# FFN intermediate residual split shared between GpSimd and the Vector engine, with the attention tail and decode schedule rearranged around it

A Trainium2 kernel in raw Bass, reviewed for correctness before it was run.

## The reference

~~~python
import numpy as np
import jax
import jax.numpy as jnp
def _softmax(x, axis=-1):
    return jax.nn.softmax(x, axis=axis)
def _gelu(x):
    return jax.nn.gelu(x, approximate=True)
def _silu(x):
    return jax.nn.silu(x)
def _sigmoid(x):
    return jax.nn.sigmoid(x)
def _layernorm(x, axis=-1, eps=1e-05):
    m = jnp.mean(x, axis=axis, keepdims=True)
    v = jnp.var(x, axis=axis, keepdims=True)
    return (x - m) / jnp.sqrt(v + eps)
def _scatter_add(tgt, idx, src, axis=0):
    return tgt.at[idx].add(src)
def _segment_sum(src, seg, n):
    return jax.ops.segment_sum(src, seg, n)
kernel_name = 'mk_adaln_d1_jaxref_r8_cd9d0f'
def setup_inputs(seed: int=0):
    np.random.seed(seed)
    _w = jnp.asarray
    def _L0_attn_setup():
        import jax, jax.numpy as jnp
        import numpy as np
        B, T, D_MODEL = (4, 512, 256)
        D_LATENT = 64
        D_COMP = 32
        THETA = 10000.0
        LN_EPS = 1e-05
        def _rope_tables(seq_len: int, dim: int):
            inv_freq = 1.0 / THETA ** (jnp.arange(0, dim, 2, dtype=jnp.float32) / dim)
            freqs = jnp.arange(seq_len, dtype=jnp.float32)[:, None] * inv_freq[None, :]
            cos = jnp.concatenate([jnp.cos(freqs), jnp.cos(freqs)], axis=-1)
            sin = jnp.concatenate([jnp.sin(freqs), jnp.sin(freqs)], axis=-1)
            return (cos, sin)
        def _rotate_half(x):
            x1, x2 = jnp.split(x, 2, axis=-1)
            return jnp.concatenate([-x2, x1], axis=-1)
        key = jax.random.key(seed)
        ks = jax.random.split(key, 8)
        s = 0.02
        return {'x': jax.random.normal(ks[0], (B, T, D_MODEL), dtype=jnp.float32), 'W_to_kv': jax.random.normal(ks[1], (D_LATENT, D_MODEL), dtype=jnp.float32) * s, 'W_compress': jax.random.normal(ks[2], (D_COMP, D_LATENT), dtype=jnp.float32) * s, 'ln_gamma': jnp.ones((D_COMP,), dtype=jnp.float32), 'ln_beta': jnp.zeros((D_COMP,), dtype=jnp.float32), 'W_q_comp': jax.random.normal(ks[3], (D_COMP, D_COMP), dtype=jnp.float32) * s, 'W_kv_comp': jax.random.normal(ks[4], (2 * D_COMP, D_COMP), dtype=jnp.float32) * s, 'W_comp2lat': jax.random.normal(ks[5], (D_LATENT, D_COMP), dtype=jnp.float32) * s, 'W_out_res': jnp.zeros((D_MODEL, D_LATENT), dtype=jnp.float32), 'b_out_res': jnp.zeros((D_MODEL,), dtype=jnp.float32)}
    _L0_attn_in = _L0_attn_setup()
    def _L0_ffn_setup():
        import jax, jax.numpy as jnp
        import numpy as np
        BLOCK_SIZE = 32
        HIDDEN_SIZE = 256
        MLP_DIM = 2048
        NVFP4_LUT = jnp.array([0.0, 0.5, 1.0, 1.5, 2.0, 3.0, 4.0, 6.0, 0.0, -0.5, -1.0, -1.5, -2.0, -3.0, -4.0, -6.0], dtype=jnp.float32)
        def dequant_nvfp4(W_packed, scales, block=BLOCK_SIZE):
            N = W_packed.shape[0]
            low = W_packed & 15
            high = W_packed >> 4 & 15
            idx = jnp.stack([low, high], axis=-1).reshape(N, -1)
            vals = NVFP4_LUT[idx]
            K = vals.shape[1]
            vals = vals.reshape(N, K // block, block) * scales[:, :, None]
            return vals.reshape(N, K)
        key = jax.random.key(seed)
        ks = jax.random.split(key, 7)
        x = jax.random.normal(ks[0], (4, 32, HIDDEN_SIZE), dtype=jnp.float32)
        gate_W_packed = jax.random.randint(ks[1], (MLP_DIM, HIDDEN_SIZE // 2), 0, 32, dtype=jnp.int32)
        gate_scales = jax.random.uniform(ks[2], (MLP_DIM, HIDDEN_SIZE // BLOCK_SIZE), dtype=jnp.float32) * 0.1 + 0.001
        up_W_packed = jax.random.randint(ks[3], (MLP_DIM, HIDDEN_SIZE // 2), 0, 32, dtype=jnp.int32)
        up_scales = jax.random.uniform(ks[4], (MLP_DIM, HIDDEN_SIZE // BLOCK_SIZE), dtype=jnp.float32) * 0.1 + 0.001
        down_W_packed = jax.random.randint(ks[5], (HIDDEN_SIZE, MLP_DIM // 2), 0, 32, dtype=jnp.int32)
        down_scales = jax.random.uniform(ks[6], (HIDDEN_SIZE, MLP_DIM // BLOCK_SIZE), dtype=jnp.float32) * 0.1 + 0.001
        return {'x': x, 'gate_W_packed': gate_W_packed, 'gate_scales': gate_scales, 'up_W_packed': up_W_packed, 'up_scales': up_scales, 'down_W_packed': down_W_packed, 'down_scales': down_scales}
    _L0_ffn_in = _L0_ffn_setup()
    _L0_c = _w((lambda *s: np.random.randn(*s).astype(np.float32) * 0.05)(1, 256))
    _L0_wmod = _w((lambda *s: np.random.randn(*s).astype(np.float32) * 0.05)(256, 6 * 256) * 256 ** (-0.5))
    _d = {'L0_attn_x': _L0_attn_in['x'], 'L0_attn_W_to_kv': _L0_attn_in['W_to_kv'], 'L0_attn_W_compress': _L0_attn_in['W_compress'], 'L0_attn_ln_gamma': _L0_attn_in['ln_gamma'], 'L0_attn_ln_beta': _L0_attn_in['ln_beta'], 'L0_attn_W_q_comp': _L0_attn_in['W_q_comp'], 'L0_attn_W_kv_comp': _L0_attn_in['W_kv_comp'], 'L0_attn_W_comp2lat': _L0_attn_in['W_comp2lat'], 'L0_attn_W_out_res': _L0_attn_in['W_out_res'], 'L0_attn_b_out_res': _L0_attn_in['b_out_res'], 'L0_ffn_gate_W_packed': _L0_ffn_in['gate_W_packed'], 'L0_ffn_gate_scales': _L0_ffn_in['gate_scales'], 'L0_ffn_up_W_packed': _L0_ffn_in['up_W_packed'], 'L0_ffn_up_scales': _L0_ffn_in['up_scales'], 'L0_ffn_down_W_packed': _L0_ffn_in['down_W_packed'], 'L0_ffn_down_scales': _L0_ffn_in['down_scales'], 'L0_c': _L0_c, 'L0_wmod': _L0_wmod}
    _x0 = _d['L0_attn_x']
    _d['L0_attn_x'] = jax.random.normal(jax.random.fold_in(jax.random.key(seed), 1), (1, 1024, 256), dtype=_x0.dtype)
    del _x0
    return _d
def reference(L0_attn_x, L0_attn_W_to_kv, L0_attn_W_compress, L0_attn_ln_gamma, L0_attn_ln_beta, L0_attn_W_q_comp, L0_attn_W_kv_comp, L0_attn_W_comp2lat, L0_attn_W_out_res, L0_attn_b_out_res, L0_ffn_gate_W_packed, L0_ffn_gate_scales, L0_ffn_up_W_packed, L0_ffn_up_scales, L0_ffn_down_W_packed, L0_ffn_down_scales, L0_c, L0_wmod):
    def _L0_attn_ref(x, W_to_kv, W_compress, ln_gamma, ln_beta, W_q_comp, W_kv_comp, W_comp2lat, W_out_res, b_out_res):
        import jax, jax.numpy as jnp
        import numpy as np
        B, T, D_MODEL = (4, 512, 256)
        D_LATENT = 64
        D_COMP = 32
        THETA = 10000.0
        LN_EPS = 1e-05
        def _rope_tables(seq_len: int, dim: int):
            inv_freq = 1.0 / THETA ** (jnp.arange(0, dim, 2, dtype=jnp.float32) / dim)
            freqs = jnp.arange(seq_len, dtype=jnp.float32)[:, None] * inv_freq[None, :]
            cos = jnp.concatenate([jnp.cos(freqs), jnp.cos(freqs)], axis=-1)
            sin = jnp.concatenate([jnp.sin(freqs), jnp.sin(freqs)], axis=-1)
            return (cos, sin)
        def _rotate_half(x):
            x1, x2 = jnp.split(x, 2, axis=-1)
            return jnp.concatenate([-x2, x1], axis=-1)
        Bx, Tx, _ = x.shape
        dc = W_compress.shape[0]
        kv_latent = x @ W_to_kv.T
        c = kv_latent @ W_compress.T
        mu = jnp.mean(c, axis=-1, keepdims=True)
        var = jnp.mean((c - mu) ** 2, axis=-1, keepdims=True)
        ch = (c - mu) * jax.lax.rsqrt(var + LN_EPS) * ln_gamma + ln_beta
        q = ch @ W_q_comp.T
        kv = ch @ W_kv_comp.T
        k, v = jnp.split(kv, 2, axis=-1)
        cos, sin = _rope_tables(Tx, dc)
        q = q * cos + _rotate_half(q) * sin
        k = k * cos + _rotate_half(k) * sin
        scale = 1.0 / jnp.sqrt(jnp.float32(dc))
        scores = jnp.einsum('btd,bsd->bts', q, k) * scale
        causal = jnp.tril(jnp.ones((Tx, Tx), dtype=bool))
        scores = jnp.where(causal[None], scores, jnp.float32(-1e+30))
        attn = jax.nn.softmax(scores, axis=-1)
        o = jnp.einsum('bts,bsd->btd', attn, v)
        z = o @ W_comp2lat.T
        out = z @ W_to_kv + z @ W_out_res.T + b_out_res
        return out
    def _L0_ffn_ref(x, gate_W_packed, gate_scales, up_W_packed, up_scales, down_W_packed, down_scales):
        import jax, jax.numpy as jnp
        import numpy as np
        BLOCK_SIZE = 32
        HIDDEN_SIZE = 256
        MLP_DIM = 2048
        NVFP4_LUT = jnp.array([0.0, 0.5, 1.0, 1.5, 2.0, 3.0, 4.0, 6.0, 0.0, -0.5, -1.0, -1.5, -2.0, -3.0, -4.0, -6.0], dtype=jnp.float32)
        def dequant_nvfp4(W_packed, scales, block=BLOCK_SIZE):
            N = W_packed.shape[0]
            low = W_packed & 15
            high = W_packed >> 4 & 15
            idx = jnp.stack([low, high], axis=-1).reshape(N, -1)
            vals = NVFP4_LUT[idx]
            K = vals.shape[1]
            vals = vals.reshape(N, K // block, block) * scales[:, :, None]
            return vals.reshape(N, K)
        B, S, H = x.shape
        xt = x.reshape(B * S, H)
        Wg = dequant_nvfp4(gate_W_packed, gate_scales)
        Wu = dequant_nvfp4(up_W_packed, up_scales)
        Wd = dequant_nvfp4(down_W_packed, down_scales)
        gate = jnp.einsum('th,nh->tn', xt, Wg)
        up = jnp.einsum('th,nh->tn', xt, Wu)
        gelu = jnp.tanh(0.7978845608028654 * (gate + 0.044715 * gate ** 3)) * gate * 0.5 + gate * 0.5
        inter = gelu * up
        out = jnp.einsum('tn,hn->th', inter, Wd)
        return out.reshape(B, S, H)
    x = L0_attn_x
    mod = (_silu(L0_c) @ L0_wmod).reshape(L0_c.shape[0], 6, 1, -1)
    sa, ca, ga, sb, cb, gb = (mod[:, 0], mod[:, 1], mod[:, 2], mod[:, 3], mod[:, 4], mod[:, 5])
    ga = (2 * (ga >= 0) - 1) * jnp.maximum(jnp.abs(ga), 0.25)
    gb = (2 * (gb >= 0) - 1) * jnp.maximum(jnp.abs(gb), 0.25)
    h = _layernorm(x, axis=-1) * (1 + ca) + sa
    x = x + ga * _L0_attn_ref(h, L0_attn_W_to_kv, L0_attn_W_compress, L0_attn_ln_gamma, L0_attn_ln_beta, L0_attn_W_q_comp, L0_attn_W_kv_comp, L0_attn_W_comp2lat, L0_attn_W_out_res, L0_attn_b_out_res)
    h = _layernorm(x, axis=-1) * (1 + cb) + sb
    x = x + gb * _L0_ffn_ref(h, L0_ffn_gate_W_packed, L0_ffn_gate_scales, L0_ffn_up_W_packed, L0_ffn_up_scales, L0_ffn_down_W_packed, L0_ffn_down_scales)
    return x
_drawn_inputs = setup_inputs
def setup_inputs(seed=0):
    import zlib
    import numpy as np
    out = dict(_drawn_inputs(seed))
    spreads = {'L0_attn_ln_gamma': (1.0, 0.6),
     'L0_attn_ln_beta': (0.0, 0.8),
     'L0_attn_W_out_res': (0.0, 0.8),
     'L0_attn_b_out_res': (0.0, 0.267)}
    factors = {'L0_attn_W_to_kv': 8.0,
     'L0_attn_W_compress': 8.0,
     'L0_attn_W_q_comp': 8.0,
     'L0_attn_W_kv_comp': 8.0,
     'L0_attn_W_comp2lat': 8.0}
    for name, (base, spread) in spreads.items():
        noise = np.random.default_rng([zlib.crc32(name.encode()), seed]).standard_normal(out[name].shape)
        drawn = base * np.exp(spread * noise) if base else spread * noise
        out[name] = jnp.asarray(drawn.astype(out[name].dtype))
    for name, factor in factors.items():
        out[name] = (out[name] * factor).astype(out[name].dtype)
    return out
~~~

## The kernel before

This version passed the check below.

Parts that the change does not touch are left out, as marked.

~~~python
from contextlib import ExitStack
import numpy as np
import concourse.bass as bass
from concourse import mybir
from concourse.alu_op_type import AluOpType as ALU
ACT = mybir.ActivationFunctionType
AX_X = mybir.AxisListType.X
F32 = mybir.dt.float32
F32R = mybir.dt.float32r
F16 = mybir.dt.float16
BF16 = mybir.dt.bfloat16
I32 = mybir.dt.int32
P = 128
T, D = 1024, 256
DLAT, DC = 64, 32
FF = 2048
TILES = T // P
HALF = 512
HT = HALF // P
KT = D // P
GROUPS = FF // (2 * P)
UNITS = 2 * GROUPS
WORDS = 3 * 2 * P
BLOCK = 32
REP = BLOCK // 2
EPS = 1e-5
SCALE = float(1.0 / np.sqrt(np.float32(DC)))
RSQRT_SEED = float(0x5F3759DF)
FP16_BIAS = 2.0 ** 14
C_ID, C_SELQ, C_SELK, C_MASK, C_MASKT, C_QM = 0, P, 2 * P, 3 * P, 4 * P, 5 * P
C_KM, C_OM, C_WM, C_N = C_QM + 1, C_QM + 2, C_QM + 3, C_QM + 4
A_KV, A_OUT, A_LAT, A_CMP, A_N = 0, D, 2 * D, 2 * D + 4 * DC, 2 * D + 5 * DC
QK = 3 * DC
OW = D + 2
B_QK, B_V, B_GAMMA, B_BETA, B_N = 0, 4 * DC, 5 * DC, 5 * DC + 1, 5 * DC + 2
SA, CA, GA, SB, CB, GB = range(6)
M_SA, M_CA, M_SB, M_CB, M_GB = 0, 2, 4, 6, 8
RING = 3
N_LN1, N_LNC, N_LN2 = 0, 2, 4
DECODE_STEPS = 7
EARLY = 2
STEPS_AT_START = 11
H0_BLOCK = 5
H1_UNIT = 12
def build_block(nc, x, wmod, c_col, attn64, attn32, b_out, consts, rope, packed, scales, out):
    with ExitStack() as ctx:
        def sb(name, shape, dt=F32):
            return ctx.enter_context(nc.sbuf_tensor(name, shape, dt))
        def sem(name):
            return ctx.enter_context(nc.semaphore(name))
        ps = ctx.enter_context(nc.psum_tensor("ps", [P, 8, 512], F32))
        flat = ps[:].rearrange("p b n -> p (b n)")
        MODA_B, GA_B, WC_B, WO_B = 4, 5, 6, 7
        GATE, UP, YT, OUT = 0, 1, 2, 4
        xres = sb("xres", [P, TILES, D])
        wmod_sb = sb("wmod_sb", [P, KT, 6 * D])
        c_sb = sb("c_sb", [P, KT])
        a64 = sb("a64", [DLAT, A_N])
        a32 = sb("a32", [DC, B_N])
        bout_sb = sb("bout_sb", [P, D])
        cst = sb("cst", [P, C_N])
        rope_sb = sb("rope_sb", [P, T])
        wbuf = sb("wbuf", [P, GROUPS, 2, WORDS])
        identb = sb("identb", [P, P], BF16)
        maskb = sb("maskb", [P, 2, P], BF16)
        idle = sb("idle", [P, 512], BF16)
        silu_t = sb("silu_t", [P, 3, KT])
        silu = sb("silu", [P, KT])
        mods = sb("mods", [P, 10])
        ga_t = sb("ga_t", [P, 2, D])
        ga_b = sb("ga_b", [P, D])
        gab = sb("gab", [P, D])
        gb_t = sb("gb_t", [P, 2, KT])
        wsum = sb("wsum", [DLAT, D])
        wo = sb("wo", [P, D])
        wo_hi = sb("wo_hi", [P, D], F32R)
        WOS = sb("WOS", [P, OW], F32R)
# ... lines 78 to 94 left out
        QS = sb("QS", [P, 2, HALF], F32R)
        KS = sb("KS", [P, T], F32R)
        VS = sb("VS", [P, TILES, 2, P], F32R)
# ... lines 98 to 100 left out
        PF = sb("PF", [P, RING, HALF])
        PH = sb("PH", [P, RING, HALF], F32R)
        PL = sb("PL", [P, RING, HALF], F32R)
        o_hi = sb("o_hi", [P, HALF], F32R)
        OS = sb("OS", [P, HALF], F32R)
        H = sb("H", [P, 2, 2, 2, HALF], F32R)
        dec_a = sb("dec_a", [P, WORDS], I32)
        dec_b = sb("dec_b", [P, WORDS], I32)
        WS = sb("WS", [P, 2, 2, 2, 3, 2 * P], F32R)
        wmod_flat = wmod_sb[:].rearrange("p k n -> p (k n)")
        gel = wmod_flat[:, 0:2 * HALF].rearrange("p (b n) -> p b n", b=2)
        inter = wmod_flat[:, 2 * HALF:4 * HALF].rearrange("p (b n) -> p b n", b=2)
        yT = wmod_flat[:, 4 * HALF:6 * HALF].rearrange("p (b n) -> p b n", b=2)
        IS = sb("IS", [P, 2, 2, HALF], F32R)
# ... lines 115 to 117 left out
        wmod_in = [sem("wmod_in0"), sem("wmod_in1")]
        grp_in = [sem(f"grp_in{g}") for g in range(GROUPS)]
        out_done = sem("out_done")
        chain = sem("chain")
# ... lines 122 to 164 left out
        p_hi = sem("p_hi")
        p_lo = sem("p_lo")
        pv_done = sem("pv_done")
        o_hi_ready = sem("o_hi_ready")
        o_ready = sem("o_ready")
        ao_done = sem("ao_done")
        x1_ready = sem("x1_ready")
        h_full = sem("h_full")
        h_hi = sem("h_hi")
        h_lo = sem("h_lo")
        dec_done = sem("dec_done")
        wgu_hi, wgu_lo, wd_hi, wd_lo = sem("wgu_hi"), sem("wgu_lo"), sem("wd_hi"), sem("wd_lo")
        gate_done, up_done, down_done = sem("gate_done"), sem("up_done"), sem("down_done")
        gelu_done, inter_done, i_hi, i_lo = sem("gelu_done"), sem("inter_done"), sem("i_hi"), sem("i_lo")
        yt_ready, y_done, y_ready = sem("yt_ready"), sem("y_done"), sem("y_ready")
        x_d = x[0].rearrange("(i p) d -> p i d", p=P)
        out_d = out[0].rearrange("(i p) d -> p i d", p=P)
        wmod_d = wmod.rearrange("(k p) n -> p k n", p=P)
        def bank(b, n=512, p0=0, p1=P):
            return ps[p0:p1, b, 0:n]
        def wgroup(g):
            return wbuf[:, g].rearrange("p e (m n) -> p e m n", m=3)
        def pieces(h):
            return [(j, c0, min(c0 + 512, P * (HT * h + j + 1)))
                    for j in range(HT) for c0 in range(0, P * (HT * h + j + 1), 512)]
        def first_col(h, b):
            return max(0, P * (b - HT * h))
        def blocks(h):
            return [(b, b + HT * h) for b in range(HT * (h + 1))]
        def all_blocks(h):
            return sum(len(blocks(g)) for g in range(h + 1))
        def v_views(h):
            v_ps = bank(4 * h + 1, HT * DC).rearrange("p (j d) -> p j d", j=HT).unsqueeze(2).to_broadcast([P, HT, 3, DC])
            return v_ps, [VS[:, HT * h:HT * (h + 1), a, 0:QK].rearrange("p j (r d) -> p j r d", r=3) for a in range(2)]
        def unit_banks(n):
            return (YT, YT + 1) if isinstance(n, int) and n == 1 else (GATE, UP)
        block = ctx.enter_context(nc.Block())
        @block.sync
        def _(sp):
            sp.dma_start(xres[:, 0:HT, :], x_d[:, 0:HT, :]).then_inc(x_in[0], 16)
            sp.dma_start(cst[:], consts).then_inc(cst_in, 16)
            sp.dma_start(wmod_sb[:, :, 0:2 * D], wmod_d[:, :, 0:2 * D]).then_inc(wmod_in[0], 16)
            sp.dma_start(xres[:, HT:, :], x_d[:, HT:, :]).then_inc(x_in[1], 16)
            sp.dma_start(wmod_sb[:, :, 2 * D:], wmod_d[:, :, 2 * D:]).then_inc(wmod_in[1], 16)
            sp.dma_start(rope_sb[:], rope).then_inc(rope_in, 16)
            for g in range(GROUPS):
                sp.dma_start(wbuf[:, g, 0, :].bitcast(I32), packed[g]).then_inc(grp_in[g], 16)
                sp.dma_start(wbuf[:, g, 1, :],
                             scales[g].unsqueeze(1).to_broadcast([P // REP, REP, WORDS])
                             ).then_inc(grp_in[g], 16)
            for h in range(2):
                sp.wait_ge(y_ready, h + 1)
                sp.dma_start(out_d[:, HT * h:HT * (h + 1), :], xres[:, HT * h:HT * (h + 1), :]).then_inc(out_done, 16)
            sp.wait_ge(out_done, 32)
        @block.scalar
        def _(act):
            act.dma_start(c_sb[:], c_col).then_inc(c_in, 16)
            act.dma_start(a64[:], attn64).then_inc(a64_in, 16)
            act.dma_start(a32[:], attn32).then_inc(a32_in, 16)
            act.dma_start(bout_sb[:], b_out.unsqueeze(0).to_broadcast([P, D])).then_inc(bout_in, 16)
            act.wait_ge(c_in, 16)
            act.activation(silu_t[:, 0, :], c_sb[:], ACT.Exp, scale=-1.0).then_inc(silu_exp, 1)
            def norm1_out(h):
                act.wait_ge(t1_done, h + 1)
                if h == 1:
                    act.wait_ge(c_done, 1)
                for k in range(KT):
                    act.activation(xnT[:, k, :], bank(4 * h + k), ACT.Copy).then_inc(t1_ready, 1)
            def qk_high(h):
# ... lines 234 to 245 left out
            def exps(h, first, last):
                for b, k in blocks(h)[first:last]:
# ... lines 248 to 254 left out
                    act.activation(PH[:, k % RING, c0:], src, ACT.Exp, scale=SCALE).then_inc(p_hi, 1)
            def out_high(h):
                act.wait_ge(pv_done, all_blocks(h))
                if h == 1:
                    act.wait_ge(o_ready, 1)
                act.activation(o_hi[:], bank(4 * h + 3), ACT.Copy).then_inc(o_hi_ready, 1)
            def stage_h(h, parts):
# ... lines 262 to 269 left out
                for e in parts:
                    act.wait_ge(h_full, 2 * h + e + 1)
                    act.activation(H[:, h, 0, e, :], hfull[:, e, :], ACT.Copy).then_inc(h_hi, 1)
            def split_gu(G, g, static=True):
                if static and G < GROUPS:
                    act.wait_ge(dec_done, G + 1)
                if not static or G >= 2:
# ... lines 277 to 279 left out
                act.activation(WS[:, par, 0, :, 0:2, :], src[:, :, 0:2, :], ACT.Copy).then_inc(wgu_hi, 1)
            def split_d(G, g, static=True):
                if not static or G >= 2:
                    act.wait_ge(down_done, 2 * G - 2)
                par = G % 2 if static else g[1]
                src = wgroup(g if static else g[0])
                act.activation(WS[:, par, 0, :, 2, :], src[:, :, 2, :], ACT.Copy).then_inc(wd_hi, 1)
            def gelu(n, b, later=True):
                act.wait_ge(gate_done, n + 1)
                if later:
                    act.wait_ge(inter_done, n - 1)
                act.activation(gel[:, b, :], bank(unit_banks(n)[0]), ACT.Gelu_apprx_tanh).then_inc(gelu_done, 1)
            def inter_hi(n, b, later=True):
                act.wait_ge(inter_done, n + 1)
                if later:
                    act.wait_ge(down_done, n - 1)
                act.activation(IS[:, b, 0, :], inter[:, b, :], ACT.Copy).then_inc(i_hi, 1)
            norm1_out(0)
            v_high(0)
            norm1_out(1)
            qk_high(0)
            max_rows(0)
            split_gu(0, 0)
            split_d(0, 0)
            exps(0, 0, 2)
            v_high(1)
            exps(0, 2, HT)
            out_high(0)
            qk_high(1)
            split_gu(1, 1)
            split_d(1, 1)
            max_rows(1)
            exps(1, 0, H0_BLOCK)
            stage_h(0, (0, 1))
            exps(1, H0_BLOCK, 2 * HT)
            out_high(1)
            for n in range(UNITS + 2):
                G = n // 2 + 1
                if n % 2 == 0 and G > 1:
                    split_gu(G, G % GROUPS)
                gelu(n, n % 2, n >= 2)
                inter_hi(n, n % 2, n >= 2)
                if n % 2 and G > 1:
                    split_d(G, G % GROUPS)
                if n in (H1_UNIT, H1_UNIT + 1):
                    stage_h(1, (n - H1_UNIT,))
            with act.Fori(0, 3) as it:
                for j in range(4):
                    k = 2 + j // 2
                    if j % 2 == 0:
                        split_gu(2 * it + (GROUPS + k), (2 * it + k, k % 2), static=False)
                    n = 4 * it + (UNITS + 2 + j)
                    gelu(n, j % 2)
                    inter_hi(n, j % 2)
                    if j % 2:
                        split_d(2 * it + (GROUPS + k), (2 * it + k, k % 2), static=False)
            for n in range(2 * UNITS - 2, 2 * UNITS):
                gelu(n, n % 2)
                inter_hi(n, n % 2)
        @block.gpsimd
        def _(pool):
            pool.memset(idle[:], 0.0).then_inc(idle_ready, 1)
            for q, (dst, value) in enumerate(((power[:], -0.5), (KS[QK:P, :].bitcast(F32), 1.0),
                                              (VS[:, :, 0, QK:P].bitcast(F32), 1.0), (VS[:, :, 1, QK:P].bitcast(F32), 0.0),
                                              (WOS[:, D:OW].bitcast(F32), 0.0),
                                              (WOS[QK:P, D:D + 1].bitcast(F32), 2.0 / DC))):
                if q:
                    pool.wait_ge(ones_ready, q)
                pool.memset(dst, value).then_inc(ones_ready, 1)
            pool.wait_ge(ones_ready, 6)
            def rsqrt(k):
                pool.wait_ge(var_ready[k], 1)
                pool.tensor_tensor(rstd[:, k, :], var[:, k, :], power[:], ALU.pow).then_inc(rstd_ready[k], 1)
            def add_bias(h):
                pool.wait_ge(gab_ready, 1)
                pool.wait_ge(x1n_ready, HT * (h + 1))
                for j in range(HT):
                    xt = xres[:, HT * h + j, :]
                    last = pool.tensor_tensor(xt, xt, gab[:], ALU.add)
                last.then_inc(xres_ready, 1)
            pool.wait_ge(a64_in, 16)
            pool.tensor_tensor(wsum[:], a64[:, A_KV:A_KV + D], a64[:, A_OUT:A_OUT + D], ALU.add).then_inc(wsum_ready, 1)
            rsqrt(N_LN1)
            pool.wait_ge(cst_in, 16)
            pool.tensor_copy(identb[:], ident).then_inc(bf_ready, 1)
            pool.tensor_copy(maskb[:].rearrange("p m n -> p (m n)"), cst[:, C_MASK:C_MASK + 2 * P]).then_inc(bf_ready, 1)
            rsqrt(N_LN1 + 1)
            rsqrt(N_LNC)
            add_bias(0)
            rsqrt(N_LNC + 1)
            add_bias(1)
            def low_gu(G, par, g):
                pool.wait_ge(wgu_hi, G + 1)
                pool.tensor_tensor(WS[:, par, 1, :, 0:2, :], wgroup(g)[:, :, 0:2, :],
                                   WS[:, par, 0, :, 0:2, :].bitcast(F32), ALU.subtract).then_inc(wgu_lo, 1)
            def low_d(G, par, g):
                pool.wait_ge(wd_hi, G + 1)
                pool.tensor_tensor(WS[:, par, 1, :, 2, :], wgroup(g)[:, :, 2, :],
                                   WS[:, par, 0, :, 2, :].bitcast(F32), ALU.subtract).then_inc(wd_lo, 1)
            for G in range(GROUPS):
                if G == 2:
                    rsqrt(N_LN2)
                low_gu(G, G % 2, G)
                if G == 2:
                    rsqrt(N_LN2 + 1)
                low_d(G, G % 2, G)
            with pool.Fori(0, GROUPS // 2) as it:
                for par in range(2):
                    low_gu(2 * it + (GROUPS + par), par, 2 * it + par)
                    low_d(2 * it + (GROUPS + par), par, 2 * it + par)
        @block.vector
        def _(dve):
            steps = [0]
            def link(ins):
                steps[0] += 1
                ins.then_inc(chain, 1)
                dve.wait_ge(chain, steps[0])
            def layer_stats(h, k):
                tiles = range(HT * h, HT * (h + 1))
                for i in tiles:
                    dve.bn_stats(stats[:, i, :], xres[:, i, :]).then_inc(chain, 1)
                    steps[0] += 1
                dve.wait_ge(chain, steps[0])
                for i in tiles:
                    dve.bn_aggr(mv[:, i, :], stats[:, i, :]).then_inc(chain, 1)
                    steps[0] += 1
                dve.wait_ge(chain, steps[0])
                dve.tensor_scalar(var[:, k, :], mv[:, HT * h:HT * (h + 1), 1], EPS, None, ALU.add).then_inc(var_ready[k], 1)
            def stats1(h):
                dve.wait_ge(x_in[h], 16)
                layer_stats(h, N_LN1 + h)
            def norm1(h):
                dve.wait_ge(rstd_ready[N_LN1 + h], 1)
                for j in range(HT):
                    i = HT * h + j
                    dve.tensor_scalar(xn[:, h, j, :], xres[:, i, :], mv[:, i, 0:1], rstd[:, N_LN1 + h, j:j + 1],
                                      ALU.subtract, ALU.mult).then_inc(x1n_ready, 1)
            def stats2(h):
                dve.wait_ge(x1_ready, HT * (h + 1))
                layer_stats(h, N_LN2 + h)
            def norm2(h, tiles):
                dve.wait_ge(rstd_ready[N_LN2 + h], 1)
                for j in tiles:
                    i = HT * h + j
                    dve.tensor_scalar(xn[:, h, j, :].rearrange("p (e k) -> p e k", e=2),
                                      xres[:, i, :].rearrange("p (k e) -> p e k", e=2),
                                      mv[:, i, 0:1], rstd[:, N_LN2 + h, j:j + 1],
                                      ALU.subtract, ALU.mult).then_inc(x2n_ready, 1)
            def compress(h):
                dve.wait_ge(c_done, h + 1)
# ... lines 430 to 452 left out
            def split_v(h):
                v_ps, (v_hi, v_lo) = v_views(h)
                dve.wait_ge(v_hi_ready, h + 1)
                dve.tensor_tensor(v_lo, v_ps, v_hi.bitcast(F32), ALU.subtract).then_inc(v_ready, 1)
            def split_qk(h):
                dst = (QS[0:QK, h, :], KS[0:QK, HALF * h:HALF * (h + 1)])
# ... lines 459 to 462 left out
            def row_max(h, first, last):
                base = len(pieces(0)) * h
                for q in range(first, last):
                    j, c0, c1 = pieces(h)[q]
                    dst = nmax_p[:, j, c0 // 512:c0 // 512 + 1] if h else nmax[:, j:j + 1]
                    dve.wait_ge(s_done, base + q + 1)
                    dve.tensor_reduce(dst, bank(4 * h + q % 3, c1 - c0), AX_X, ALU.max, negate=True).then_inc(s_max, 1)
                if h and last == len(pieces(h)):
                    dve.wait_ge(s_max, base + last)
                    dve.tensor_reduce(nmax[:, HT:], nmax_p[:], AX_X, ALU.min).then_inc(nm_ready, 1)
            def probs_low(h, first, last):
                for b, k in blocks(h)[first:last]:
# ... lines 475 to 479 left out
                    dve.tensor_tensor(PL[:, k % RING, c0:], PF[:, k % RING, c0:], PH[:, k % RING, c0:].bitcast(F32),
                                      ALU.subtract).then_inc(p_lo, 1)
            def out_stack(h):
                dve.wait_ge(o_hi_ready, h + 1)
                if h == 1:
# ... lines 485 to 495 left out
            def h_low(h, parts):
                for e in parts:
                    dve.wait_ge(h_hi, 2 * h + e + 1)
                    dve.tensor_tensor(H[:, h, 1, e, :], hfull[:, e, :], H[:, h, 0, e, :].bitcast(F32),
                                      ALU.subtract).then_inc(h_lo, 1)
            def decode(g, first=0, last=DECODE_STEPS):
                bits = wbuf[:, g, 0, :].bitcast(I32)
# ... lines 503 to 507 left out
                for s in range(first, last):
                    if s:
                        dve.wait_ge(chain, steps[0])
                    steps[0] += s < DECODE_STEPS - 1
                    if s == 0:
                        dve.tensor_scalar(dec_a[:], bits, 0xFF, None, ALU.bitwise_and).then_inc(chain, 1)
                    elif s == 1:
                        dve.tensor_scalar(dec_b[:], dec_a[:], 4097.0, None, ALU.mult).then_inc(chain, 1)
                    elif s == 2:
                        dve.tensor_scalar(dec_a[:], dec_b[:], 0x70007, 9, ALU.bitwise_and,
                                          ALU.logical_shift_left).then_inc(chain, 1)
                    elif s == 3:
                        dve.tensor_scalar(dec_b[:], dec_b[:], 0x80008, 12, ALU.bitwise_and,
                                          ALU.logical_shift_left).then_inc(chain, 1)
                    elif s == 4:
                        dve.tensor_tensor(dec_a[:], dec_a[:], dec_b[:], ALU.bitwise_or).then_inc(chain, 1)
                    elif s == 5:
                        dve.scalar_tensor_tensor(wbuf[:, g, 0, :], vals[:, :, 0], FP16_BIAS, wbuf[:, g, 1, :],
                                                 ALU.mult, ALU.mult).then_inc(chain, 1)
                    else:
                        dve.scalar_tensor_tensor(wbuf[:, g, 1, :], vals[:, :, 1], FP16_BIAS, wbuf[:, g, 1, :],
                                                 ALU.mult, ALU.mult).then_inc(dec_done, 1)
            def decode_more(first, last):
                for s in range(first, min(last, DECODE_STEPS * (GROUPS - EARLY))):
                    decode(EARLY + s // DECODE_STEPS, s % DECODE_STEPS, s % DECODE_STEPS + 1)
            def steps_before(n):
                return STEPS_AT_START + n if n <= 3 else STEPS_AT_START + 3 + 7 * (n - 3) // 2
            def inter_full(n, b, later=True):
                dve.wait_ge(up_done, n + 1)
                dve.wait_ge(gelu_done, n + 1)
                if later:
                    dve.wait_ge(i_hi, n - 1)
                    dve.wait_ge(i_lo, n - 1)
                dve.tensor_tensor(inter[:, b, :], bank(unit_banks(n)[1]), gel[:, b, :], ALU.mult).then_inc(inter_done, 1)
            def inter_low(n, b, later=True):
                dve.wait_ge(i_hi, n + 1)
                if later:
                    dve.wait_ge(down_done, n - 1)
                dve.tensor_tensor(IS[:, b, 1, :], inter[:, b, :], IS[:, b, 0, :].bitcast(F32),
                                  ALU.subtract).then_inc(i_lo, 1)
            def scale_out(h):
                dve.wait_ge(down_done, UNITS * (h + 1))
                if h == 1:
                    dve.wait_ge(y_done, 1)
                for k in range(KT):
                    dve.tensor_scalar(yT[:, k, :], bank(YT + k), mods[:, M_GB + k:M_GB + k + 1], None,
                                      ALU.mult).then_inc(yt_ready, 1)
            def residual2(h):
                dve.wait_ge(y_done, h + 1)
                xt = xres[:, HT * h:HT * (h + 1), :]
                dve.tensor_tensor(xt, flat[:, OUT * 512:OUT * 512 + HT * D].rearrange("p (j d) -> p j d", j=HT), xt,
                                  ALU.add).then_inc(y_ready, 1)
            stats1(0)
            dve.wait_ge(silu_exp, 1)
            link(dve.tensor_scalar(silu_t[:, 1, :], silu_t[:, 0, :], 1.0, None, ALU.add))
            link(dve.reciprocal(silu_t[:, 2, :], silu_t[:, 1, :]))
            dve.tensor_tensor(silu[:], c_sb[:], silu_t[:, 2, :], ALU.mult).then_inc(silu_ready, 1)
            dve.wait_ge(wc_done, 1)
            wc_ps = bank(WC_B, KT * DC).rearrange("p (k d) -> p k d", k=KT)
            link(dve.tensor_reduce(wc_mean[:], wc_ps, AX_X, ALU.add))
            link(dve.tensor_scalar(wc_mean[:], wc_mean[:], 1.0 / DC, None, ALU.mult))
            link(dve.tensor_tensor(wcc[:], wc_ps, wc_mean[:].unsqueeze(2).to_broadcast([P, KT, DC]), ALU.subtract))
            norm1(0)
            stats1(1)
            dve.wait_ge(moda_done, 1)
            dve.tensor_copy(mods[:, M_SA:M_SA + KT], bank(MODA_B)[:, M_SA:M_SA + KT]).then_inc(sa_ready, 1)
            link(dve.tensor_scalar(mods[:, M_CA:M_CA + KT], bank(MODA_B)[:, M_CA:M_CA + KT], 1.0, None, ALU.add))
            for k in range(KT):
                dve.tensor_scalar(wcm[:, k, :], wcc[:, k, :], mods[:, M_CA + k:M_CA + k + 1], None,
                                  ALU.mult).then_inc(wcm_ready, 1)
            def gate_floor(dst, src, tmp):
                link(dve.tensor_scalar(tmp[:, 0, :], src, 0.0, 2.0, ALU.is_ge, ALU.mult))
                link(dve.tensor_scalar(tmp[:, 0, :], tmp[:, 0, :], -1.0, None, ALU.add))
                link(dve.tensor_tensor(tmp[:, 1, :], src, tmp[:, 0, :], ALU.mult))
# ... lines 582 to 603 left out
            dve.wait_ge(modb_done, 1)
            modb = bank(WO_B)[:, D:D + 10]
            link(dve.tensor_copy(mods[:, M_SB:M_SB + KT], modb[:, M_SB:M_SB + KT]))
            link(dve.tensor_scalar(mods[:, M_CB:M_CB + KT], modb[:, M_CB:M_CB + KT], 1.0, None, ALU.add))
            gate_floor(mods[:, M_GB:M_GB + KT], modb[:, M_GB:M_GB + KT], gb_t)
            dve.sem_inc(modb_ready, 1)
            row_max(0, 0, HT)
            compress(1)
            decode(0, 6)
            normc(1)
            gamma_beta(1)
            decode(1, 0, 2)
            probs_low(0, 0, 2)
            rotate(1)
            split_v(1)
            probs_low(0, 2, 3)
            decode(1, 2, 4)
            probs_low(0, 3, HT)
            decode(1, 4)
            out_stack(0)
            decode_more(0, 2)
            split_qk(1)
            row_max(1, 0, len(pieces(1)))
            residual1(0, range(HT))
            probs_low(1, 0, 1)
            stats2(0)
            probs_low(1, 1, 3)
            norm2(0, range(HT))
            probs_low(1, 3, H0_BLOCK)
            decode_more(2, 5)
            h_low(0, (0, 1))
            for b in range(H0_BLOCK, 2 * HT):
                probs_low(1, b, b + 1)
                decode_more(b, b + 1)
            decode_more(8, 9)
            out_stack(1)
            decode_more(9, STEPS_AT_START)
            for n in range(UNITS + 2):
                inter_full(n, n % 2, n >= 2)
                decode_more(steps_before(n), steps_before(n) + 1)
                inter_low(n, n % 2, n >= 2)
                if n < 2:
                    residual1(1, (2 * n, 2 * n + 1))
                elif n == 2:
                    stats2(1)
                elif n in (H1_UNIT - 3, H1_UNIT - 2):
                    first = 2 * (n - H1_UNIT + 3)
                    norm2(1, (first, first + 1))
                elif n in (H1_UNIT + 1, H1_UNIT + 2):
                    h_low(1, (n - H1_UNIT - 1,))
                decode_more(steps_before(n) + 1, steps_before(n + 1))
            scale_out(0)
            with dve.Fori(0, 3) as it:
                for j in range(4):
                    n = 4 * it + (UNITS + 2 + j)
                    inter_full(n, j % 2)
                    inter_low(n, j % 2)
            residual2(0)
            for n in range(2 * UNITS - 2, 2 * UNITS):
                inter_full(n, n % 2)
                inter_low(n, n % 2)
            scale_out(1)
            residual2(1)
        @block.tensor
        def _(pe):
            def mm(o, lhsT, rhs, start=True, stop=True):
                return pe.matmul(o, lhsT, rhs, start=start, stop=stop)
            def products(o, pairs):
                for k, (a, b) in enumerate(pairs):
                    last = mm(o, a, b, k == 0, k == len(pairs) - 1)
                return last
            def mod_columns(o, vec, paired):
                for k in range(KT):
                    base = vec * D + (k if paired else k * P)
                    step = 2 if paired else 1
                    for kt in range(KT):
                        last = mm(o[:, k:k + 1], wmod_sb[:, kt, base:base + step * (P - 1) + 1:step],
                                  silu[:, kt:kt + 1], kt == 0, kt == KT - 1)
                return last
            def stay_warm(b, count):
                for _ in range(count):
                    mm(bank(b), idle[:, 0:P], idle[:])
            pe.wait_ge(idle_ready, 1)
            stay_warm(WC_B, 14)
            pe.wait_ge(a64_in, 16)
            for k in range(KT):
                last = mm(bank(WC_B)[:, DC * k:DC * (k + 1)], a64[:, A_KV + P * k:A_KV + P * (k + 1)],
                          a64[:, A_CMP:A_CMP + DC])
            last.then_inc(wc_done, 1)
            pe.wait_ge(wsum_ready, 1)
            mm(bank(WO_B, D), a64[:, A_LAT:A_LAT + 4 * DC], wsum[:]).then_inc(wo_done, 1)
            stay_warm(MODA_B, 5)
            pe.wait_ge(silu_ready, 1)
            pe.wait_ge(wmod_in[0], 16)
            mod_columns(bank(MODA_B)[:, M_SA:M_SA + KT], SA, False)
# ... lines 699 to 734 left out
            def scores(h, first, last):
# ... lines 736 to 739 left out
                for q in range(first, last):
# ... lines 741 to 745 left out
                    diag = c1 == P * (i + 1)
                    last = mm(o, QS[0:QK, h, P * j:P * (j + 1)], KS[0:QK, c0:c1], True, not diag)
                    if diag:
                        last = mm(o[:, c1 - c0 - P:], identb[:], maskb[:, 0, :], False, True)
                    last.then_inc(s_done, 1)
            def max_rows(h):
# ... lines 752 to 759 left out
            def key_scores(h, b, k):
# ... lines 761 to 766 left out
                diag = b >= HT * h
                last = mm(ps[:, 4 * h + b % 3, c0:HALF], KS[:, P * b:P * (b + 1)], QS[:, h, c0:], True, not diag)
                if diag:
                    last = mm(ps[:, 4 * h + b % 3, c0:c0 + P], identb[:], maskb[:, 1, :], False, True)
                last.then_inc(st_done, 1)
            def attend(h, b, k):
# ... lines 773 to 776 left out
                for q, (v, p) in enumerate(((0, PH), (0, PL), (1, PH))):
                    last = mm(ps[:, 4 * h + 3, c0:HALF], VS[:, b, v, :], p[:, k % RING, c0:], b == 0 and q == 0, b == end and q == 2)
                last.then_inc(pv_done, 1)
            def output(h):
# ... lines 781 to 784 left out
            def transpose2(h):
# ... lines 786 to 789 left out
                last.then_inc(t2_done, 1)
            def gate_up(n, G, h, par, e, first=False, later=True):
                banks = unit_banks(n)
                if first:
# ... lines 794 to 798 left out
                for m, (dst, done) in enumerate(zip(banks, (gate_done, up_done))):
                    if later:
                        pe.wait_ge((gelu_done, inter_done)[m], n)
                    products(bank(dst), [(WS[:, par, a, k, m, P * e:P * (e + 1)], H[:, h, b, k, :])
                                         for a, b in ((0, 0), (0, 1), (1, 0)) for k in range(2)]).then_inc(done, 1)
            def down(n, G, h, par, e, first=False, last=False, any_h=None):
                pe.wait_ge(i_hi, n + 1)
                pe.wait_ge(i_lo, n + 1)
                if e == 0:
                    pe.wait_ge(wd_hi, G + 1)
                    pe.wait_ge(wd_lo, G + 1)
                if first and h == 1:
                    pe.wait_ge(yt_ready, KT)
                for k in range(KT):
                    for q, (a, b) in enumerate(((0, 0), (0, 1), (1, 0))):
                        ins = mm(bank(YT + k), WS[:, par, a, e, 2, P * k:P * (k + 1)], IS[:, e, b, :],
                                 first and q == 0, last and q == 2)
                ins.then_inc(down_done, 1)
            def untranspose(h):
                pe.wait_ge(yt_ready, KT * (h + 1))
# ... lines 819 to 838 left out
            pe.wait_ge(wo_ready, 1)
            for m, vec, paired in ((M_SB, SB, True), (M_CB, CB, True), (M_GB, GB, False)):
                last = mod_columns(bank(WO_B)[:, D + m:D + m + KT], vec, paired)
            last.then_inc(modb_done, 1)
# ... lines 843 to 859 left out
            for b, k in blocks(1):
# ... lines 861 to 863 left out
                if b == H0_BLOCK - 1:
                    transpose2(0)
            gate_up(0, 0, 0, 0, 0, first=True, later=False)
            attend(1, b - 1, k - 1)
            attend(1, b, k)
            for n in range(1, UNITS + 3):
                gate_up(n, n // 2, n // UNITS, n // 2 % 2, n % 2, first=n == UNITS, later=n > 1)
                if n == 1:
                    output(1)
                elif n == H1_UNIT:
                    transpose2(1)
                d = n - 2
# ... lines 876 to 878 left out
            with pe.Fori(0, 3) as it:
                for j in range(4):
                    u, d = 3 + j, 1 + j
                    gate_up(4 * it + (UNITS + u), 2 * it + (GROUPS + u // 2), 1, u // 2 % 2, u % 2)
                    down(4 * it + (UNITS + d), 2 * it + (GROUPS + d // 2), 1, d // 2 % 2, d % 2)
            n = 2 * UNITS - 1
            gate_up(n, n // 2, 1, n // 2 % 2, 1)
# ... lines 886 to 888 left out
def kernel(**inputs):
# ... lines 890 to 919 left out
    def by_group(w):
        k = w.shape[1]
        return w.reshape(GROUPS, P, 2, k).transpose(0, 3, 2, 1).reshape(GROUPS, k, 2 * P)
    def down_by_group(w):
        return w.T.reshape(GROUPS, -1, D)
    packed = np.ascontiguousarray(np.concatenate([
        by_group(a["L0_ffn_gate_W_packed"]), by_group(a["L0_ffn_up_W_packed"]),
# ... lines 927 to 938 left out
    args = [nc.dram_tensor(k, v.shape, mybir.dt.from_np(v.dtype), kind="ExternalInput").ap() for k, v in ins.items()]
    out = nc.dram_tensor("out", (1, T, D), F32, kind="ExternalOutput").ap()
# ... lines 941 to 943 left out
~~~

## The change

The Vector engine is the busy engine during the first half of the FFN, since it decodes weights, forms `inter` and subtracts its rounded high part. The change gives that subtraction for the first `POOL_UNITS` units to GpSimd, interleaved with its weight residuals `low_gu` and `low_d`. From unit 14 on the Vector engine takes it back, after waiting for GpSimd's last increment. The attention output's high part and stack are also moved behind the first gelu and `inter_full`, so the FFN pipeline can start earlier.

~~~diff
--- before.py
+++ after.py
@@ -38,8 +38,9 @@
 RING = 3
 N_LN1, N_LNC, N_LN2 = 0, 2, 4
 DECODE_STEPS = 7
 EARLY = 2
+POOL_UNITS = 14
 STEPS_AT_START = 11
 H0_BLOCK = 5
 H1_UNIT = 12
 def build_block(nc, x, wmod, c_col, attn64, attn32, b_out, consts, rope, packed, scales, out):
@@ -195,8 +196,15 @@
             return sum(len(blocks(g)) for g in range(h + 1))
         def v_views(h):
             v_ps = bank(4 * h + 1, HT * DC).rearrange("p (j d) -> p j d", j=HT).unsqueeze(2).to_broadcast([P, HT, 3, DC])
             return v_ps, [VS[:, HT * h:HT * (h + 1), a, 0:QK].rearrange("p j (r d) -> p j r d", r=3) for a in range(2)]
+        def inter_low(engine, n, b, later=True):
+            engine.wait_ge(inter_done, n + 1)
+            engine.wait_ge(i_hi, n + 1)
+            if later:
+                engine.wait_ge(down_done, n - 1)
+            engine.tensor_tensor(IS[:, b, 1, :], inter[:, b, :], IS[:, b, 0, :].bitcast(F32),
+                                 ALU.subtract).then_inc(i_lo, 1)
         def unit_banks(n):
             return (YT, YT + 1) if isinstance(n, int) and n == 1 else (GATE, UP)
         block = ctx.enter_context(nc.Block())
         @block.sync
@@ -311,14 +319,15 @@
             max_rows(1)
             exps(1, 0, H0_BLOCK)
             stage_h(0, (0, 1))
             exps(1, H0_BLOCK, 2 * HT)
-            out_high(1)
             for n in range(UNITS + 2):
                 G = n // 2 + 1
                 if n % 2 == 0 and G > 1:
                     split_gu(G, G % GROUPS)
                 gelu(n, n % 2, n >= 2)
+                if n == 0:
+                    out_high(1)
                 inter_hi(n, n % 2, n >= 2)
                 if n % 2 and G > 1:
                     split_d(G, G % GROUPS)
                 if n in (H1_UNIT, H1_UNIT + 1):
@@ -379,11 +388,19 @@
             for G in range(GROUPS):
                 if G == 2:
                     rsqrt(N_LN2)
                 low_gu(G, G % 2, G)
-                if G == 2:
+                n = 2 * G - 4
+                if G >= 2 and n < POOL_UNITS:
+                    inter_low(pool, n, n % 2, n >= 2)
+                if G == 3:
                     rsqrt(N_LN2 + 1)
                 low_d(G, G % 2, G)
+                if G >= 2 and n < POOL_UNITS:
+                    inter_low(pool, n + 1, (n + 1) % 2, n + 1 >= 2)
+                if G == GROUPS - 1:
+                    for n in range(n + 2, POOL_UNITS):
+                        inter_low(pool, n, n % 2)
             with pool.Fori(0, GROUPS // 2) as it:
                 for par in range(2):
                     low_gu(2 * it + (GROUPS + par), par, 2 * it + par)
                     low_d(2 * it + (GROUPS + par), par, 2 * it + par)
@@ -538,14 +555,8 @@
                 if later:
                     dve.wait_ge(i_hi, n - 1)
                     dve.wait_ge(i_lo, n - 1)
                 dve.tensor_tensor(inter[:, b, :], bank(unit_banks(n)[1]), gel[:, b, :], ALU.mult).then_inc(inter_done, 1)
-            def inter_low(n, b, later=True):
-                dve.wait_ge(i_hi, n + 1)
-                if later:
-                    dve.wait_ge(down_done, n - 1)
-                dve.tensor_tensor(IS[:, b, 1, :], inter[:, b, :], IS[:, b, 0, :].bitcast(F32),
-                                  ALU.subtract).then_inc(i_lo, 1)
             def scale_out(h):
                 dve.wait_ge(down_done, UNITS * (h + 1))
                 if h == 1:
                     dve.wait_ge(y_done, 1)
@@ -634,15 +645,17 @@
             h_low(0, (0, 1))
             for b in range(H0_BLOCK, 2 * HT):
                 probs_low(1, b, b + 1)
                 decode_more(b, b + 1)
-            decode_more(8, 9)
-            out_stack(1)
-            decode_more(9, STEPS_AT_START)
+            decode_more(8, STEPS_AT_START)
             for n in range(UNITS + 2):
                 inter_full(n, n % 2, n >= 2)
-                decode_more(steps_before(n), steps_before(n) + 1)
-                inter_low(n, n % 2, n >= 2)
+                if n == 0:
+                    out_stack(1)
+                elif n >= POOL_UNITS:
+                    if n == POOL_UNITS:
+                        dve.wait_ge(i_lo, n)
+                    inter_low(dve, n, n % 2)
                 if n < 2:
                     residual1(1, (2 * n, 2 * n + 1))
                 elif n == 2:
                     stats2(1)
@@ -650,19 +663,19 @@
                     first = 2 * (n - H1_UNIT + 3)
                     norm2(1, (first, first + 1))
                 elif n in (H1_UNIT + 1, H1_UNIT + 2):
                     h_low(1, (n - H1_UNIT - 1,))
-                decode_more(steps_before(n) + 1, steps_before(n + 1))
+                decode_more(steps_before(n), steps_before(n + 1))
             scale_out(0)
             with dve.Fori(0, 3) as it:
                 for j in range(4):
                     n = 4 * it + (UNITS + 2 + j)
                     inter_full(n, j % 2)
-                    inter_low(n, j % 2)
+                    inter_low(dve, n, j % 2)
             residual2(0)
             for n in range(2 * UNITS - 2, 2 * UNITS):
                 inter_full(n, n % 2)
-                inter_low(n, n % 2)
+                inter_low(dve, n, n % 2)
             scale_out(1)
             residual2(1)
         @block.tensor
         def _(pe):
~~~

## The check

The check is the build for the chip, then a run in the instruction-level simulator with its race detector on. The run must end, and the outputs must be finite and agree with the reference within bounds. The ways it can end:

A. it passes
B. a data race: two accesses to the same memory (SBUF, PSUM or DRAM) that nothing orders, a PSUM bank conflict among them
C. a semaphore race: a wait that different increments can meet, or an increment or clear that is not ordered with a wait and can change what the wait sees
D. deadlock or hang: instructions wait on each other for ever, whether the build finds the cycle, the simulator stops, or the run times out
E. NaN or inf turns up in an output or on the way
F. wrong values: finite, but they differ from the reference by more than the check allows
G. a read of memory that was never written or still holds another tile's data, or an access out of bounds
H. the build refuses the kernel: no space, an operand or instruction that the hardware rules do not allow, or a check of the builder such as low-precision accumulation
I. the chip stops the program with an error

## The review, before the run

**GpSimd order against the weight pipeline (highest risk).** GpSimd runs one in-order stream, so each `inter_low(pool, ...)` now sits behind the waits of `low_gu` and `low_d`. At G = 2, n = 0, the stream is `rsqrt(N_LN2)`, `low_gu(2)`, `inter_low(0)`, `low_d(2)`, `inter_low(1)`.

- `low_gu(2)` waits `wgu_hi >= 3`. ScalarE gives that in `split_gu(2)` at the start of its trip n = 2. This needs decode of group 2, which is among the 11 steps done before the loop, and `inter_done >= 2`. `inter_full(0)` and `inter_full(1)` have no `i_lo` wait. It is reachable.
- `inter_low(0)` waits `inter_done >= 1` and `i_hi >= 1`, both already met. `i_lo` becomes 1 and `down(0)` can run.
- `low_d(2)` waits `wd_hi >= 3`. The prelude gives two increments, `split_d(0, 0)` and `split_d(1, 1)`. The third is `split_d(2)`, at the end of ScalarE's trip n = 3.
- Before that, `inter_hi(3)` waits `down_done >= 2`. `split_d(2)` itself has `act.wait_ge(down_done, 2 * G - 2)`, also 2, because it overwrites the parity-0 down weights that units 0 and 1 use.
- `down_done` reaches 2 only through `down(1)`, which has `pe.wait_ge(i_lo, n + 1)`, so `i_lo >= 2`.
- The second `i_lo` increment is `inter_low(1)`, which GpSimd reaches only after `low_d(2)`.

The cycle is `low_d(2)` → `split_d(2)` → `down(1)` → `inter_low(1)` → `low_d(2)`. No other engine increments `i_lo` at this point, since the Vector engine's calls start at n = 14.

VectorE joins the stall. `inter_full(3)` waits `i_lo >= 2`, so `inter_done` stops at 3 and ScalarE sticks in `inter_hi(3)`. TensorE finishes `gate_up(3)` and stops in `down(1)`. GpSimd stops in `low_d(2)` with `wd_hi` at 2. The waits do not depend on timing. In the earlier version the subtraction was on VectorE, so a late `low_d(2)` did not withhold `i_lo`.

**Moved `out_high(1)` and `out_stack(1)`.** ScalarE does `gelu(0)`, then `out_high(1)`, then `inter_hi(0)`. VectorE does `inter_full(0)`, then `out_stack(1)`. `gate_up(0)` precedes the last two `attend` calls on TensorE, and `inter_full(0)` needs only `up_done` and `gelu_done`. There is no cycle here. Bank 7 is read by `out_high(1)` after `pv_done >= 12`, while `gate_up` uses banks 0 to 3, so there is no new bank conflict.

**`gel` and `inter` over `wmod_sb`.** `gelu(0)` no longer follows the `pv_done` wait, but `gate_done` comes from a TensorE matmul issued after all the shown `mod_columns` reads. TensorE completes in order, so this is ordered.

**`IS` and `inter` reuse.** The shared `inter_low` waits `inter_done`, `i_hi` and, for n >= 2, `down_done >= n - 1`. `inter_full` still waits `i_hi` and `i_lo` before rewriting `inter`. These guards hold across engines.

**`i_lo` with two producers.** `dve.wait_ge(i_lo, n)` at n = 14 puts GpSimd's 14 increments before VectorE's first. Counts are 14 on GpSimd and 4 on VectorE in the first loop, then 12 and 2. The total is 32, matching the 32 units.

**Decode count.** Merging the two `decode_more` calls covers the same ranges, so `dec_done` totals are unchanged.

**Build rules and numerics.** GpSimd touches only SBUF here (`inter`, `IS`). The subtraction has the same operands and dtypes as before.

The place that deserves the least trust is `low_d(G, G % 2, G)` standing before `inter_low(pool, n + 1, ...)`: unit 2G − 3 must finish `down` before `split_d(G)` may write.

Chances: A 2%, B 1%, C 1%, D 94%, E 0.5%, F 0.5%, G 0.5%, H 0.5%, I 0%.

Forecast: D

## The result

The version deadlocked.

~~~text
DeadlockException: Deadlock detected!
simulate(): machine quiescent with 19 timeline(s) still parked — deadlock:
  core 0 I-1622: parked on DeviceAcquire { device: Engine { engine: PE, component: WAIT_STAGE }, role: OTHER, parts: DeviceParts { mask: 65535, mode: 0 } }
  core 0 I-1622: parked on SemWait { wait: SyncWait { sync_type: semaphore, id: 194, ant_name: Some("i_lo"), wait_mode: sem_ge_imm, wait_value: Some(2), wait_reg: None }, receive_overhead_ns: 29 }
  core 0 I-1623: parked on DeviceAcquire { device: Engine { engine: PE, component: WAIT_STAGE }, role: OTHER, parts: DeviceParts { mask: 65535, mode: 0 } }
  core 0 I-1624: parked on DeviceAcquire { device: Engine { engine: PE, component: WAIT_STAGE }, role: OTHER, parts: DeviceParts { mask: 65535, mode: 0 } }
  core 0 I-1625: parked on DeviceAcquire { device: Engine { engine: PE, component: WAIT_STAGE }, role: OTHER, parts: DeviceParts { mask: 65535, mode: 0 } }
  core 0 I-1626: parked on DeviceAcquire { device: Engine { engine: PE, component: WAIT_STAGE }, role: OTHER, parts: DeviceParts { mask: 65535, mode: 0 } }
  core 0 I-1627: parked on DeviceAcquire { device: Engine { engine: PE, component: WAIT_STAGE }, role: OTHER, parts: DeviceParts { mask: 65535, mode: 0 } }
  core 0 I-1630: parked on DeviceAcquire { device: Engine { engine: PE, component: WAIT_STAGE }, role: OTHER, parts: DeviceParts { mask: 65535, mode: 0 } }
  core 0 I-204: parked on SemWait { wait: SyncWait { sync_type: semaphore, id: 192, ant_name: Some("inter_done"), wait_mode: sem_ge_imm, wait_value: Some(4), wait_reg: None }, receive_overhead_ns: 4 }
  core 0 I-502: parked on SemWait { wait: SyncWait { sync_type: semaphore, id: 186, ant_name: Some("wd_hi"), wait_mode: sem_ge_imm, wait_value: Some(3), wait_reg: None }, receive_overhead_ns: 35 }
  core 0 I-504: parked on DeviceAcquire { device: Engine { engine: Pool, component: WAIT_STAGE }, role: OTHER, parts: DeviceParts { mask: 65535, mode: 0 } }
  core 0 I-75: parked on SemWait { wait: SyncWait { sync_type: semaphore, id: 197, ant_name: Some("y_ready"), wait_mode: sem_ge_imm, wait_value: Some(1), wait_reg: None }, receive_overhead_ns: 0 }
  core 0 I-976: parked on SemWait { wait: SyncWait { sync_type: semaphore, id: 194, ant_name: Some("i_lo"), wait_mode: sem_ge_imm, wait_value: Some(2), wait_reg: None }, receive_overhead_ns: 7 }
  core 0 I-978: parked on DeviceAcquire { device: Engine { engine: DVE, component: WAIT_STAGE }, role: OTHER, parts: DeviceParts { mask: 65535, mode: 0 } }
  Core 0: ACT waits for DVE, DVE waits for PL, PL waits for ACT.
[cut]
~~~

## The repair

A later version passed the same check. Against the failing version:

~~~diff
--- before.py
+++ after.py
@@ -33,19 +33,19 @@
 QK = 3 * DC
 OW = D + 2
 B_QK, B_V, B_GAMMA, B_BETA, B_N = 0, 4 * DC, 5 * DC, 5 * DC + 1, 5 * DC + 2
 SA, CA, GA, SB, CB, GB = range(6)
 M_SA, M_CA, M_SB, M_CB, M_GB = 0, 2, 4, 6, 8
 RING = 3
 N_LN1, N_LNC, N_LN2 = 0, 2, 4
 DECODE_STEPS = 7
 EARLY = 2
-POOL_UNITS = 14
+POOL_UNITS = 2 * (GROUPS - 1)
 STEPS_AT_START = 11
 H0_BLOCK = 5
 H1_UNIT = 12
 def build_block(nc, x, wmod, c_col, attn64, attn32, b_out, consts, rope, packed, scales, out):
     with ExitStack() as ctx:
         def sb(name, shape, dt=F32):
             return ctx.enter_context(nc.sbuf_tensor(name, shape, dt))
         def sem(name):
             return ctx.enter_context(nc.semaphore(name))
@@ -379,33 +379,31 @@
             add_bias(1)
             def low_gu(G, par, g):
                 pool.wait_ge(wgu_hi, G + 1)
                 pool.tensor_tensor(WS[:, par, 1, :, 0:2, :], wgroup(g)[:, :, 0:2, :],
                                    WS[:, par, 0, :, 0:2, :].bitcast(F32), ALU.subtract).then_inc(wgu_lo, 1)
             def low_d(G, par, g):
                 pool.wait_ge(wd_hi, G + 1)
                 pool.tensor_tensor(WS[:, par, 1, :, 2, :], wgroup(g)[:, :, 2, :],
                                    WS[:, par, 0, :, 2, :].bitcast(F32), ALU.subtract).then_inc(wd_lo, 1)
-            for G in range(GROUPS):
-                if G == 2:
-                    rsqrt(N_LN2)
+            for G in range(2):
                 low_gu(G, G % 2, G)
-                n = 2 * G - 4
-                if G >= 2 and n < POOL_UNITS:
-                    inter_low(pool, n, n % 2, n >= 2)
-                if G == 3:
+                low_d(G, G % 2, G)
+            rsqrt(N_LN2)
+            for n in range(POOL_UNITS):
+                G = n // 2 + 1
+                if n % 2 == 0 and G > 1:
+                    low_gu(G, G % 2, G)
+                inter_low(pool, n, n % 2, n >= 2)
+                if n % 2 and G > 1:
+                    low_d(G, G % 2, G)
+                if n == 2:
                     rsqrt(N_LN2 + 1)
-                low_d(G, G % 2, G)
-                if G >= 2 and n < POOL_UNITS:
-                    inter_low(pool, n + 1, (n + 1) % 2, n + 1 >= 2)
-                if G == GROUPS - 1:
-                    for n in range(n + 2, POOL_UNITS):
-                        inter_low(pool, n, n % 2)
             with pool.Fori(0, GROUPS // 2) as it:
                 for par in range(2):
                     low_gu(2 * it + (GROUPS + par), par, 2 * it + par)
                     low_d(2 * it + (GROUPS + par), par, 2 * it + par)
         @block.vector
         def _(dve):
             steps = [0]
             def link(ins):
                 steps[0] += 1
~~~

## Which parts matter

Each of these was run through the same check:

- only the part of the repair at lines 42 to 42 (from `POOL_UNITS = 14`) of the failing version: deadlocked, as before
- only the part of the repair at lines 388 to 402 (from `for G in range(GROUPS):`) of the failing version: passed the check

## Why

**The fault.** GpSimd runs its stream in order. In the body of `for G in range(GROUPS):` the changed code puts `low_d(G, G % 2, G)` before `inter_low(pool, n + 1, (n + 1) % 2, n + 1 >= 2)`, with `n = 2 * G - 4`. For G = 2 the order is `rsqrt(N_LN2)`, `low_gu(2)`, `inter_low(0)`, `low_d(2)`, `inter_low(1)`.

`low_d(2)` is the waiter: `pool.wait_ge(wd_hi, G + 1)` asks for 3. Behind it stands `inter_low(1)`, which holds the second increment of `i_lo`. No other engine can give that increment, since VectorE calls `inter_low` only from n = 14.

The third `wd_hi` increment is `split_d(2)` on ScalarE, issued in trip n = 3 after `inter_hi(3)`. The two before it are `split_d(0, 0)` and `split_d(1, 1)`. `inter_hi(3)` first waits `inter_done >= 4`. VectorE's fourth `inter_done` is `inter_full(3)`, which first waits `i_lo >= 2` through `dve.wait_ge(i_lo, n - 1)`.

**How the message arises.** The wait values match this order.

- `wd_hi` at 3 is `low_d(2)` on GpSimd.
- `inter_done` at 4 fits `inter_hi(3)` on ScalarE.
- `i_lo` at 2 appears twice. It fits `inter_full(3)` on VectorE and, for the PE instruction, `down(1)`.

The cycle is ScalarE on VectorE, VectorE on GpSimd, GpSimd on ScalarE, as the last tool line says: "ACT waits for DVE, DVE waits for PL, PL waits for ACT." SyncEngine's wait on `y_ready` is a consequence.

TensorE gives a second closed path. `split_d(2)` itself waits `down_done >= 2`, and `down(1)` waits `i_lo >= 2`. So the order would fail even without VectorE's wait (not run). By the same arithmetic it is inverted for every G from 2 up: `split_d(G)` needs `down(2G - 3)`, and hence `inter_low(2G - 3)`.

**The repair.** The new GpSimd loop runs over units and follows ScalarE's own order. `low_gu(G)` goes before the even unit's `inter_low`. `low_d(G)` goes after the odd unit's, with `G = n // 2 + 1`. So `low_d(2)` now follows `inter_low(3)`, and everything `split_d(2)` needs from GpSimd, by the waits shown, has been issued before GpSimd waits for it. This removes the cycle itself; no wait or count was weakened.

The run of that loop alone, with `POOL_UNITS = 14`, passed. The new constant alone deadlocked as before. With FF = 2048 and P = 128, GROUPS is 8 and `2 * (GROUPS - 1)` is 14, so that line leaves the program the same. It only records that 14 units carry the loop exactly to group 7.

Within the replaced loop, `rsqrt(N_LN2)` keeps its place after `low_d(1)`. `rsqrt(N_LN2 + 1)` still follows `inter_low(2)`. Neither was tested apart, but neither stands in the cycle.

**Not settled.** A smaller change, moving `inter_low(n + 1)` ahead of `low_d(G)` inside the old loop, also breaks the cycle by the waits shown (not run). Some wait lines of `split_gu` and of the TensorE loop are left out above.

## On a chip

A chip would hang too, since no order of arrival can meet these waits, and the run would end in a timeout. The waits in the code show this, together with the Trainium skill, whose PSUM page gives GpSimd a strict FIFO queue and whose page "Debugging Trainium Hangs" lists unsatisfiable semaphore waits as a cause of hangs.

## The review in hindsight

The review was right in letter and cause. The deciding step was to write out GpSimd's stream for G = 2 and ask what `low_d(2)` needs before it can pass: "The second `i_lo` increment is `inter_low(1)`, which GpSimd reaches only after `low_d(2)`." It also counted that `wd_hi` stands at 2 after the prelude, and that no other engine raises `i_lo` before unit 14.

Its predicted stopping points, `inter_hi(3)`, `inter_full(3)`, `down(1)` and `low_d(2)`, agree with the parked waits. One small difference remains: its named cycle runs through `split_d(2)` and `down(1)`, while the tool reports the one through VectorE, because ScalarE stops at `inter_done` before it reaches `split_d(2)`. The review stated that stop as well, so nothing was lost.

## What to carry to other kernels

When work moves to another engine, write out that engine's in-order stream and check, for each wait, that nothing standing later in the same stream is needed to meet it. Counts can balance over the whole program, as the 32 `i_lo` increments did here, and the order can still deadlock. The interleaving that passed in this case copied the order in which the partner engine produces the items, with the down-weight residual placed after the unit whose consumer frees that weight buffer.
